# A change to a kernel

A Trainium2 kernel in raw Bass. Each change is traced through the code before it is run; then its result is given, and at the end why.

## The inputs

The reference program's inputs, by name, type and shape:

~~~text
x: float32 [6250, 256]
src: int32 [100000]
dst: int32 [100000]
L0_gnn_W: float32 [256, 256]
L0_gnn_bias: float32 [256]
L0_mix_Wqkv: float32 [256, 768]
L0_mix_Wproj: float32 [256, 256]
L0_mix_bproj: float32 [256]
L0_mix_ln_g: float32 [256]
L0_mix_ln_b: float32 [256]
L0_mix_Wg1: float32 [256, 64]
L0_mix_bg1: float32 [64]
L0_mix_Wg2: float32 [64, 256]
L0_mix_bg2: float32 [256]
L0_ffn_attention_mask: float32 [8, 1, 1, 512]
L0_ffn_wr: float32 [256, 1]
L0_ffn_br: float32 [1]
L0_ffn_w1: float32 [256, 1024]
L0_ffn_b1: float32 [1024]
L0_ffn_w2: float32 [1024, 256]
L0_ffn_b2: float32 [256]
~~~

## The kernel

This version passes the check below. Parts that the changes do not touch are left out, as marked.

~~~python
import itertools
import struct
from contextlib import ExitStack, contextmanager
import concourse.bass as bass
from concourse import mybir
F32 = mybir.dt.float32
BF16 = mybir.dt.bfloat16
F16 = mybir.dt.float16
I32 = mybir.dt.int32
ALU = mybir.AluOpType
ACT = mybir.ActivationFunctionType
AX = mybir.AxisListType
NODES, C, EDGES = 6250, 256, 100000
# ... lines 14 to 20 stand in the diff
KEEP = NODES // 2 - 1
EPS = 1e-5
TILE = 128
COLS = 1024
LOGF = 10
NB = 34
GROUP = 2
GEDGE = GROUP * TILE
ROUND = NB // GROUP
HOTS = 8
NOH = HOTS * GROUP
# ... lines 32 to 41 stand in the diff
NOROW, NOWIN, BASE = 127, 63, 0x20000000
EMPTY = struct.unpack("<f", struct.pack("<I", BASE | NOWIN << COLBITS + ROWBITS | NOROW << COLBITS))[0]
PART = 2 * C
# ... lines 45 to 50 left out
COARSE = 6
STEPS = 3, 6
# ... lines 53 to 65 stand in the diff
NXL = NW // XCH
EARLY = 768
KT_BANK = (4, 5)
EARLY_LOG = 8
SPRAY = 112
SPILL = 4
def gps_layer(nc, x, src, dst, W, bias, Wqkv, Wproj, bproj, ln_g, ln_b, Wg1, bg1, Wg2, bg2,
# ... lines 73 to 75 left out
    with ctx:
        def sb(name, shape, dt=F32):
            return ctx.enter_context(nc.sbuf_tensor(name, shape, dt))
        def sem(name):
            return ctx.enter_context(nc.semaphore(name))
        bank = [ctx.enter_context(nc.psum_tensor(f"bank{i}", [128, 512], F32)) for i in range(8)]
# ... lines 82 to 87 left out
        keyA = sb("keyA", [128, COLS])
        keyB = sb("keyB", [128, COLS])
        col_of = sb("col_of", [128, COLS], I32)
        row_of = sb("row_of", [128, COLS])
        e_int = keyB[0:EP, 0:EC].bitcast(I32)
        gath = sb("gath", [128, NB, PART], F16)
        qkv = gath[:, NB - 6:NB, :].rearrange("p s c -> p (s c)").bitcast(F32).rearrange("p (c n) -> p c n", c=2)
        gath_flat = gath[0:EP, :, :].rearrange("p s c -> p (s c)").bitcast(BF16)
        hot_win = gath_flat[:, 0:NW * HCH].rearrange("p (b w j) -> p b w j", w=NW, j=RUN)
        onehot = sb("onehot", [128, NOH, 128], BF16)
# ... lines 98 to 104 stand in the diff
        x_raw = spent_all[0:P, :].rearrange("p (n c) -> p n c", n=NXR)
        iota_i = row_of[:, 0:128].bitcast(I32)
        iota_f = sb("iota_f", [128, 128])
        iota_b = sb("iota_b", [128, 128], BF16)
        part_i = sb("part_i", [128, 1], I32)
        part_f = sb("part_f", [128, 1])
        sign_i = sb("sign_i", [128, 8], I32)
        sign_t = sb("sign_t", [128, 8], I32)
        sign = sb("sign", [128, 8])
        ident = sb("ident", [128, 128])
        ident_b = sb("ident_b", [128, 128], BF16)
        lower = sb("lower", [128, 128])
        heads = sb("heads", [128, 128])
        ones = sb("ones", [128, 256])
# ... lines 119 to 122 left out
        wss = sb("wss", [128, 2])
        wsc = sb("wsc", [128, 2])
# ... lines 125 to 129 left out
        diag = WqT[:, :, :].rearrange("p a c -> p (a c)").rearrange("p (u n) -> p u n", u=4)
# ... lines 131 to 145 left out
        bn = sb("bn", [P, 2, 6])
# ... lines 147 to 149 left out
        nmr = sb("nmr", [P, NW])
        r2 = sb("r2", [P, NW])
# ... lines 152 to 168 stand in the diff
        gate_tmp = sb("gate_tmp", [128, NBLK])
        hg = gate_tmp[0:P, 2 * P:2 * P + 2 * GH].rearrange("p (j n) -> p j n", j=2)
        due_row = gate_tmp[0:1, :].bitcast(I32)
# ... lines 172 to 178 left out
        rows_h = sb("rows_h", [65, C], BF16)
# ... lines 180 to 186 left out
        ctxn = lnb_wide
# ... lines 188 to 202 left out
        hid = keyB[:, 0:HC * P].rearrange("p (k n) -> p k n", k=HC)
# ... lines 204 to 215 left out
        thr = sb("thr", [P, 2])
        want = sb("want", [P, 2])
# ... lines 218 to 226 stand in the diff
        s_xr = [sem(f"s_xr{j}") for j in range(NXR)]
        s_hself = [sem(f"s_hself{j}") for j in range(2)]
        s_xt = [sem(f"s_xt{j}") for j in range(2)]
        s_tab = [sem(f"s_tab{j}") for j in range(NPARTS)]
        s_idx = [sem(f"s_idx{j}") for j in range(len(IDX_PARTS))]
        s_x = [sem(f"s_in{j}") for j in range(NXL)]
# ... lines 233 to 241 stand in the diff
                flat = held[m // 8][:, m % 8 * 2 * P:m % 8 * 2 * P + n]
# ... lines 243 to 245 left out
        out_v = out.rearrange("(p w) c -> p w c", w=NW)
        tab_v = table.rearrange("(p w) c -> p w c", w=NW)
        out_groups = [(0, 2), (2, 5)] + [(g * 5, g * 5 + 5) for g in range(1, 9)] + [(45, 48), (48, 50)]
        row_parts = ((0, SPRAY), (SPRAY, P))
        def at_head(eng, first, end):
            return nc.Fori(first, end, engines=(eng.engine,), head_slot={eng.engine: 0})
        @contextmanager
        def counted(eng, name, first, end):
            count = eng.alloc_register(name)
            eng.reg_mov(count, first)
            nc.br(name + "_loop", engines=(eng.engine,))
            with nc.body(name + "_loop", valid_engines=(eng.engine,)):
# ... lines 258 to 260 left out
                eng.br_lt(count, end, on_true=name + "_loop", on_false=name + "_end")
            nc.switch_bb(name + "_end")
# ... lines 263 to 272 stand in the diff
                                 x_v[lo:hi, q * XCH:(q + 1) * XCH, :]).then_inc(s_x[q], 16)
# ... lines 274 to 280 left out
            for to, of in late:
                sp.dma_start(to, of).then_inc(s["wload"], 16)
            with nc.allow_non_contiguous_dma(reason="a short vector onto partitions"):
# ... lines 284 to 299 stand in the diff
                for lo, hi in row_parts:
                    sp.dma_start(tab_v[lo:hi, m, :], parts[lo:hi, n, :, :].rearrange("p a c -> p (a c)")).then_inc(s_tab[n], 16)
            for m in range(NW):
                table_rows(m)
            sp.wait_ge(s["tabs"], 1)
            sp.sem_inc(s["freed"], ROUND - LAG)
            def indices(i, part):
                lo, hi = IDX_PARTS[part]
                sp.dma_start(idx_stage[:, lo * GROUP:hi * GROUP],
                             col_of[:, bass.ds(i * NB + lo * GROUP, (hi - lo) * GROUP)]).then_inc(s_idx[part], 16)
            def landed(i, k):
# ... lines 311 to 321 stand in the diff
                for part, (lo, hi) in enumerate(IDX_PARTS):
                    for k in range(lo, hi):
# ... lines 324 to 327 left out
            for lo, hi in out_groups:
                sp.wait_ge(s["final"], hi)
# ... lines 330 to 332 left out
        def _(g):
# ... lines 334 to 344 left out
            g.affine_select(out=heads[:, :], in_=ones[:, 0:128], compare_op=ALU.is_ge, fill=0.0, base=0,
                            pattern=[[-32, 4], [0, 32]], channel_multiplier=1).then_inc(s["const2"], 1)
            g.wait_ge(s["const2"], 3)
            g.affine_select(out=heads[:, :], in_=heads[:, :], compare_op=ALU.is_ge, fill=0.0, base=31,
                            pattern=[[32, 4], [0, 32]], channel_multiplier=-1).then_inc(s["const2"], 1)
            g.tensor_copy(ident_b[:, :], ident[:, :]).then_inc(s["const2"], 1)
            g.wait_ge(s["const2"], 5)
            g.wait_ge(s["wsc"], 1)
            for o in range(2):
                g.tensor_scalar(diag[:, o, :], ident[:, :], wun[:, o:o + 1], None, ALU.mult).then_inc(s["diag"], 1)
                g.tensor_scalar(diag[:, 2 + o, :], ident[:, :], b_col[:, o:o + 1], None, ALU.mult).then_inc(s["diag"], 1)
            for m in range(NW):
                j, n = m % 2, m % NPARTS
                g.wait_ge(s["hev"], m + 1)
                g.tensor_tensor(parts[:, n, 1, :], h_s[:, j, :], parts[:, n, 0, :], ALU.subtract).then_inc(s["split"], 1)
            for n in range(NPARTS):
                g.wait_ge(s_tab[n], tab_landed(NW, n))
            g.wait_ge(s["tabs"], 1)
# ... lines 363 to 369 left out
                        g.sem_inc(s["issued"], 1)
# ... lines 371 to 376 left out
        def _(a):
            for n, free in (("zT", 1), ("gelu", 1)):
                a.sem_inc(s[n], free)
            first = [
                (W_in[:, :, :], W.rearrange("(o p) i -> p o i", p=128)),
                (qkv[:, :, :], Wqkv.rearrange("(c p) n -> p c n", p=128)),
                (Wg1_in[:, :, :], Wg1.rearrange("(c p) n -> p c n", p=128)),
# ... lines 384 to 389 stand in the diff
                a.dma_start(lng[:, :], ln_g.rearrange("(c p) -> p c", p=128)).then_inc(s["wmain"], 16)
                a.dma_start(lnb[:, :], ln_b.rearrange("(c p) -> p c", p=128)).then_inc(s["wmain"], 16)
                a.dma_start(b_col[:, :], bias.rearrange("(c p) -> p c", p=128)).then_inc(s["wmain"], 16)
                a.dma_start(bg1_t[:, :], bg1.rearrange("(p a) -> p a", a=1)).then_inc(s["wmain"], 16)
# ... lines 394 to 469 left out
            def exponents(m):
                j = m % 2
                a.wait_ge(s_xr[m % NXR], m // NXR * 16 + 16)
                if m >= 2:
                    a.wait_ge(s["ctxp"], m - 1)
                a.activation(x_n[:, j, 0:C], x_raw[:, m % NXR, :], ACT.Identity, bias=nmr[:, m:m + 1],
                             scale=rstd[:, m:m + 1]).then_inc(s["xnr"], 1)
                a.wait_ge(s["kv"], m + 1)
                a.activation(ek[:, j, :], bank[4 + j][0:P, 0:C], ACT.Exp).then_inc(s["ekv"], 1)
            def x_rows(m):
# ... lines 480 to 486 stand in the diff
            for n in range(0, MAINS_FIRST[0]):
                h_out(n)
            a.wait_ge(s["kmt"], 1)
            a.activation(row_f[:, :], bank[3][0:1, C:2 * C], ACT.Copy, scale=-1.0).then_inc(s["kmx"], 1)
# ... lines 491 to 543 left out
        def _(t):
# ... lines 545 to 548 left out
            def histogram(n):
                t.wait_ge(s["hotr"], n + 1)
                for u in range(HCH):
                    last = t.matmul(bank[3][:, 0:NW], hot_row[:, u // RUN, :, u % RUN], hot_win[:, u // RUN, :, u % RUN],
                                    start=False, stop=False, skip_group_check=True)
                last.then_inc(s["hist"], 1)
# ... lines 555 to 574 left out
            def turn(m):
                t.wait_ge(s["xn"], m + 1)
                if m >= 2:
                    t.wait_ge(s["xstore"], m - 1)
                for c in range(2):
                    last = t.transpose(bank[m % 2][:, c * P:(c + 1) * P], xn[:, m % 2, c * 128:(c + 1) * 128], ident[0:P, 0:P])
                last.then_inc(s["tp"], 1)
# ... lines 582 to 603 left out
            def gate(m):
# ... lines 605 to 610 left out
                last.then_inc(s["gps"], 1)
            turn(0)
            for m in range(NW):
                if m in HIST_AT:
                    histogram(1 + HIST_AT.index(m))
# ... lines 616 to 624 stand in the diff
                    turn_gate(m - 1)
# ... lines 626 to 632 left out
            def main(m):
# ... lines 634 to 639 left out
            def keys_of(m):
# ... lines 641 to 645 left out
                t.matmul(bank[4 + j][0:P, 0:C], ones_b[0:65, 0:P], rows_b[:, :], start=False, stop=True).then_inc(s["kv"], 1)
            def contexts(m):
                j = m % 2
                t.wait_ge(s["xnr"], m + 1)
                t.wait_ge(s["ekv"], m + 1)
                for half in range(2):
                    last = t.matmul(bank[6 + half][:, 0:C + 1], ek[:, j, half * 128:(half + 1) * 128], x_n[:, j, 0:C + 1],
# ... lines 653 to 659 stand in the diff
            t.wait_ge(s["kmaxd"], NPAIR + 1)
            for half in range(2):
                last = t.transpose(bank[3][0:1, C + half * 128:C + (half + 1) * 128], kmax[:, half:half + 1], ident[:, :])
            last.then_inc(s["kmt"], 1)
            t.wait_ge(s["gate"], NW)
            for n in range(*MAINS_FIRST):
                main(n)
# ... lines 667 to 677 stand in the diff
                for n in range(MAINS_FIRST[1] + 2 * m, MAINS_FIRST[1] + 2 * m + 2):
# ... lines 679 to 681 left out
            t.wait_ge(s["sumcp"], 2)
# ... lines 683 to 687 left out
            t.wait_ge(s["sumtc"], 1)
# ... lines 689 to 692 left out
            last.then_inc(s["vdone"], 1)
            loops = itertools.count()
# ... lines 695 to 706 stand in the diff
                    slots, hot_slots = bass.ds(q % ROUND, 1), bass.ds(made % HOTS, 1)
                    for u in range(GROUP):
# ... lines 709 to 713 left out
                            last.wait_op(s["oh"], t.lower_val(made), "sem-ge")
# ... lines 715 to 758 left out
            def window(w, j, nth, first=False, last=False):
# ... lines 760 to 766 left out
                if not first:
                    down(w - 1)
# ... lines 769 to 775 stand in the diff
            for c in range(2):
                for half in range(2):
                    last = t.matmul(bank[4][:, c * C + half * 128:c * C + (half + 1) * 128],
                                    WqT[:, half, c * 128:(c + 1) * 128], ctxn[:, half, :], start=True, stop=True)
            last.then_inc(s["wqcp"], 1)
            t.wait_ge(s["wqcd"], 1)
# ... lines 782 to 803 left out
        def _(v):
            made = [0]
            def step(ins):
# ... lines 807 to 812 stand in the diff
            step(nc.vector.tensor_copy(iota_b[:, :], iota_f[:, :]))
            step(nc.vector.tensor_copy(part_f[:, :], part_i[:, :]))
            step(nc.vector.tensor_scalar(minus_row[:, :], iota_f[:, 0:NW], -float(1 << ROWBITS), None, ALU.mult))
            step(nc.vector.tensor_scalar(part_no[:, :], part_f[:, :], float(ROUND), -float(LAG), ALU.mult, ALU.add))
            step(nc.vector.tensor_scalar(block_no[:, :], iota_f[:, 0:ROUND], part_no[:, :], None, ALU.add))
            step(nc.vector.memset(ones_b[:, :], 1.0))
# ... lines 819 to 832 stand in the diff
            step(nc.vector.tensor_copy(row_b, row_i))
# ... lines 834 to 848 stand in the diff
                v.wait_ge(s[made_of], ready)
                for k in range(3):
                    step(nc.vector.tensor_copy(rows[32 * k:32 * k + 1, :], row_f[:, :]))
                    if k < 2:
                        step(nc.vector.tensor_copy(row_part[:, :], row_f[:, :]))
                        step(nc.vector.tensor_tensor(row_f[:, :], row_f[:, :], row_part[:, :], ALU.subtract))
# ... lines 855 to 869 left out
            cur = [keyA, keyB]
            stages = [0]
            peeks = [0]
            def peek():
                n = peeks[0]
                v.wait_ge(s["kT"], n + 1)
                nc.vector.tensor_reduce(kpart[:, n, :], bank[KT_BANK[n % NB_KT]][:, 0:4 * P].rearrange("p (h n) -> p h n", h=2),
                                        AX.X, ALU.max).then_inc(s["kmaxd"], 1)
                peeks[0] += 1
            def exchange(lo_in, hi_in, lo_out, hi_out, quarters=4, open_keys=True):
                nc.vector.tensor_tensor(lo_out, lo_in, hi_in, ALU.min).then_inc(s["chain"], 1)
                nc.vector.tensor_tensor(hi_out, lo_in, hi_in, ALU.max).then_inc(s["chain"], 1)
                made[0] += 2
                v.wait_ge(s["chain"], made[0])
                cur.reverse()
                if open_keys:
                    before = stages[0]
                    stages[0] += quarters
                    if peeks[0] < NPAIR and stages[0] >= PEEK * (peeks[0] - PEEK_FROM) - PEEK_LEAD:
                        peek()
                        if peeks[0] == NPAIR:
                            v.wait_ge(s["kmaxd"], NPAIR)
                            nc.vector.tensor_reduce(kmax[:, :], kpart[:, :, :].rearrange("p i h -> p h i"), AX.X,
                                                    ALU.max).then_inc(s["kmaxd"], 1)
                    if before < KMAX_AT <= stages[0]:
                        split_row(rows_b, "kmx", 1)
                        v.sem_inc(s["kmr"], 1)
            def distance(d):
                a, b = (k[:, :].rearrange("p (n two d) -> p n two d", two=2, d=d) for k in cur)
                exchange(a[:, :, 0, :], a[:, :, 1, :], b[:, :, 0, :], b[:, :, 1, :])
            def swap_blocks():
                step(nc.vector.transpose(cur[1][:, :], cur[0][:, :]))
# ... lines 902 to 907 stand in the diff
                if e == k - 1:
                    a, b = (q.rearrange("p (n s) -> p n s", s=size) for q in (a, b))
                    back = a[:, :, size - 1:size // 2 - 1:-1] if size > 2 else a[:, :, 1:2]
                    exchange(a[:, :, 0:size // 2], back, b[:, :, 0:size // 2], b[:, :, size // 2:size],
                             (hi - lo) // 256, open_keys)
                else:
                    a, b = (q.rearrange("p (n two d) -> p n two d", two=2, d=1 << e) for q in (a, b))
                    exchange(a[:, :, 0, :], a[:, :, 1, :], b[:, :, 0, :], b[:, :, 1, :], (hi - lo) // 256, open_keys)
            local = [(k, e) for k in range(1, LOGF + 1) for e in range(k - 1, -1, -1)]
            early = [(k, e) for k, e in local if k <= EARLY_LOG]
            step(nc.vector.tensor_scalar(keyA[:, 0:EARLY], keyA[:, 0:EARLY], sign[:, 0:1], None, ALU.mult))
            def lead(lo, hi):
                for k, e in early[lo:hi]:
                    local_stage(k, e, 0, EARLY, open_keys=False)
# ... lines 922 to 935 left out
            nc.vector.tensor_tensor(b_col[:, :], b_col[:, :], wsc[:, :], ALU.mult).then_inc(s["wsc"], 1)
            def statistics():
                v.wait_ge(s["kps"], 1)
                nc.vector.tensor_tensor(bg1_t[:, :], bank[6][0:GH, 0:1], bg1_t[:, :], ALU.add).then_inc(s["bg1"], 1)
# ... lines 940 to 947 left out
                v.sem_inc(s["stats"], 1)
                step(nc.vector.tensor_tensor(nwt[:, 0, :], var[:, :], rstd[:, :], ALU.mult))
                step(nc.vector.tensor_tensor(nwt[:, 0, :], nwt[:, 0, :], rstd[:, :], ALU.mult))
# ... lines 951 to 1044 stand in the diff
            v.wait_ge(s["xnr"], NW)
# ... lines 1046 to 1057 stand in the diff
                    slots = bass.ds(made % HOTS, 1)
                    for u in range(GROUP):
# ... lines 1060 to 1063 left out
                    last.then_inc(s["oh"], 1)
# ... lines 1065 to 1086 left out
                v.sem_inc(s["issued"], 1)
                nc.vector.tensor_tensor(agg[:, :], agg[:, :], unscale[:, :], ALU.mult).then_inc(s["xh"], 1)
                v.wait_ge(s["xh"], w * 2 + 2)
                v.sem_inc(s["issued"], 1)
# ... lines 1091 to 1094 left out
                v.sem_inc(s["issued"], 1)
# ... lines 1096 to 1123 left out
            def window(w, j, nth, first=False, last=False):
                bounds = None if last else bounds_of(w + 1)
# ... lines 1126 to 1138 left out
            for half in range(2):
                last = nc.vector.scalar_tensor_tensor(ctxn[:, half, :], bank[5][:, half * 128:(half + 1) * 128], rden[:, half:half + 1],
# ... lines 1141 to 1170 left out
                nc.vector.tensor_copy(half_k[:, 1, :], sel_i[:, :]).then_inc(s["halves"], 1)
            def last_but_one():
                fed(NW - 2)
            aside = [low_part, last_but_one]
# ... lines 1175 to 1237 left out
def kernel(**inputs):
# ... lines 1239 to 1244 left out
    for name in _INS:
        a = _np.ascontiguousarray(inputs[name])
        arrays[f"in_{name}"] = a
        args.append(nc.dram_tensor(f"in_{name}", a.shape, _mybir.dt.from_np(a.dtype), kind="ExternalInput").ap())
    args.append(nc.dram_tensor("out_0", (NODES, C), _mybir.dt.float32, kind="ExternalOutput").ap())
# ... lines 1250 to 1252 left out
~~~

## The check

Each version is built for the chip and then run in the instruction-level simulator with its race detector on. The run must end, and the outputs must be finite and agree with the reference within bounds. A version can fail by a data race, a semaphore race, a deadlock, NaN or inf, wrong values, a read of memory that it has not written, or a refusal by the build. The simulator fills memory that was never written with NaN and refuses most reads of bytes that still belong to an earlier tile. The race detector takes semaphore waits and drains, with what follows from them, as order. Queue order serves between TensorE's matmuls and transposes, except in the row-tile case below; on another engine it does not order a compute instruction's write after an earlier compute instruction's read, whatever the distance. It also counts as data races, when nothing orders them, two engines on one PSUM bank and 32-partition quadrant, reads included; two matmuls from different row tiles of one tiling mode into one bank and quadrant; and two Pool instructions in which different Q7 cores both read or both write the same 16 partitions, the cores being counted from each operand's start partition. A wait on an engine's compute instruction covers its earlier compute instructions. Most reads of SBUF or PSUM bytes last written under another tensor's name are refused, padding included.

## Change 1, to the kernel above

~~~diff
--- before.py
+++ after.py
@@ -14,7 +14,11 @@
 P = 125
 NW = NODES // P
 NPAIR = NW // 2
-EP, EC = 125, EDGES // 125
+EP, GROUPS, LANES = 128, 4, 32
+EW = EDGES // EP
+SPARE = (EDGES - EP * EW) // GROUPS
+EC = 784
+assert EP * EW + GROUPS * SPARE == EDGES and SPARE <= LANES and EW < EC
 GH = C // 4
 HID = 4 * C
 HC = HID // 128
@@ -32,10 +36,13 @@
 NBLK = (EDGES + GEDGE - 1) // GEDGE
 NROUND = NBLK // ROUND
 assert NROUND * ROUND == NBLK
+PAD_ROW = NODES + 3 * NW - 1
 LAG = 2
 NXR = 4
-MERGE_DOWN_TO = {4: 3, 5: 4, 6: 6, 7: 8}
-HCH = 200
+DUE_MAX = 32000
+LEVELS_IN_GROUP = 5
+STAY_TURNED = 4
+HCH = 196
 NHIST = EC // HCH
 RUN = 4
 COLBITS, ROWBITS = 13, 7
@@ -53,13 +60,14 @@
 SEARCH = sum(STEPS)
 IDX_PARTS = ((0, 4), (4, 8), (8, 12), (12, ROUND))
 NB_KT = 2
-PEEK_FROM, PEEK, PEEK_LEAD = 7, 12, 20
+PEEK_FROM, PEEK, PEEK_LEAD = 10, 12, -15
 KMAX_AT = PEEK * (NPAIR - 1 - PEEK_FROM) + 20
-HELD = 16
-HIST_AT = (3, 9, 15)
+HELD = 24
+HIST_AT = (2, 11, 20)
 WSS_AT = 2
-KEYS_AT = 37
-FIRST_ROWS = (NB + 7) // 8
+KEYS_AT = 42
+FIRST_LANES = (NB + LANES - 1) // LANES
+USED_LANES = (NBLK * GROUP + LANES - 1) // LANES
 MAINS_FIRST = (8, 16)
 LEADS = (2, 12, 17, 22, 26)
 XCH = 10
@@ -98,7 +106,8 @@
         onehot_g = onehot[:, :, :].rearrange("p (g u) r -> p g (u r)", u=GROUP)
         gath_g = gath[:, :, :].rearrange("p (g u) c -> p g (u c)", u=GROUP)
         idx_stage = sb("idx_stage", [128, NB], I32)
-        sorted_keys = keyA
+        tile_keys = keyB
+        tiles_below = tile_keys[:, 800:800 + 2 * (NW - 1)].rearrange("p (a w) -> p a w", a=2)
         row_b = onehot[0:EP, :, :].rearrange("p a b -> p (a b)")[:, 0:EC]
         win_b = onehot[0:EP, :, :].rearrange("p a b -> p (a b)")[:, 1024:1024 + EC]
         spent_all = onehot[:, :, :].rearrange("p a b -> p (a b)").bitcast(F32)
@@ -152,17 +161,15 @@
         deg = sb("deg", [P, NW])
         norm = sb("norm", [P, NW])
         nwt = sb("nwt", [P, 3, NW])
-        cnt = spent_all[:, 0 * NW:1 * NW]
-        til = spent_all[:, 1 * NW:2 * NW]
-        til_i = spent_all[:, 2 * NW:3 * NW].bitcast(I32)
-        scan = spent_all[:, 5 * NW:6 * NW]
         first_block = sb("first_block", [1, NW], I32)
         end_block = sb("end_block", [1, NW], I32)
+        made_row = sb("made_row", [1, NW], I32)
+        bound_row = sb("bound_row", [128, NW])
+        lane_i = sb("lane_i", [128, 1], I32)
         visits_due = sb("visits_due", [128, ROUND], I32)
         minus_row = sb("minus_row", [128, NW])
         block_no = sb("block_no", [128, ROUND])
         part_no = sb("part_no", [128, 1])
-        starts_upto = row_of[:, 0:ROUND * (NW - 1)].rearrange("p (k w) -> p k w", w=NW - 1)
         xn = sb("xn", [P, 2, C])
         h_s = sb("h_s", [P, 2, C])
         parts = sb("parts", [P, NPARTS, 2, C], F16)
@@ -218,9 +225,9 @@
         tmp1 = nwt[:, 0, 0:LEVELS]
         above = nwt[:, 1, 0:LEVELS + 1]
         coef = spent[:, 10 * NW:11 * NW]
-        names = ("edges wload wmain const const2 wtp wev hotr hist stats normd rowsh wss wsc diag nwt bn bna bg1 kps cntp chain sortd "
-                 "keyp tabs final issued outs xn tp hid main hgv gtp ghT gps gate hev split xstore "
-                 "moved kT kmaxd cntd kmt kmx kmr kv ekv xnr ctxp sumcp sumtp sumtc vdone ctxn wqcp wqcd oh arrived visits freed due duerow selfused "
+        names = ("edges wload wmain const const2 wtp wev hotr hist stats normd rowsh wss wsc diag nwt bn bna bg1 kps cntp chain "
+                 "counted tabs final issued outs xn tp hid main hgv gtp ghT gps gate hev split xstore "
+                 "moved kT kmaxd cntd kmt kmx kmr kv ekv xnr ctxp sumcp sumtp sumtc vdone ctxn wqcp wqcd pads oh arrived visits freed due duerow selfused "
                  "op og pp xb xm sum xh low x1 st nt zed ge zwt ztp zT hp gelu yp yv base halves csum").split()
         s = {n: sem("s_" + n) for n in names}
         s_slot = [sem(f"s_slot{j}") for j in range(NB)]
@@ -233,9 +240,12 @@
         def tab_landed(m, n):
             return 32 * len(range(n, m, NPARTS))
         block = ctx.enter_context(nc.Block())
-        src_v = src.rearrange("(p j) -> p j", p=EP)
-        dst_v = dst.rearrange("(p j) -> p j", p=EP)
+        src_v, dst_v = (of[0:EP * EW].rearrange("(p j) -> p j", p=EP) for of in (src, dst))
+        src_s, dst_s = (of[EP * EW:EDGES].rearrange("(g p a) -> g p a", g=GROUPS, a=1) for of in (src, dst))
         held = [of[:, :, :].rearrange("p a c -> p (a c)") for of in (w1_sb, w2_sb)]
+        held_at = (NW * HCH // 2 + 63) // 64 * 64
+        held.append(gath[:, :, :].rearrange("p s c -> p (s c)").bitcast(F32)[:, held_at:held_at + 8 * 2 * P])
+        assert held_at + 8 * 2 * P <= (NB - 6) * C
         def turned_x(m, ahead=1):
             n = ahead * 2 * P
             if m < HELD:
@@ -263,10 +273,10 @@
         @block.sync
         def _(sp):
             halves = ((0, SPRAY), (SPRAY, P))
-            for lo, hi in halves:
-                sp.dma_start(e_int[lo:hi, :], src_v[lo:hi, :]).then_inc(s["edges"], 16)
-            for lo, hi in halves:
-                sp.dma_start(col_of[lo:hi, 0:EC], dst_v[lo:hi, :]).then_inc(s["edges"], 16)
+            for lo, hi in ((0, SPRAY), (SPRAY, EP)):
+                sp.dma_start(e_int[lo:hi, 0:EW], src_v[lo:hi, :]).then_inc(s["edges"], 16)
+            for lo, hi in ((0, SPRAY), (SPRAY, EP)):
+                sp.dma_start(col_of[lo:hi, 0:EW], dst_v[lo:hi, :]).then_inc(s["edges"], 16)
             for q in range(NXL):
                 for lo, hi in halves:
                     sp.dma_start(big_g[lo:hi, q * XCH:(q + 1) * XCH, :],
@@ -284,16 +294,13 @@
                 sp.dma_start(b1_sb[:, :], b1.rearrange("(c p) -> p c", p=128)).then_inc(s["wload"], 16)
             sp.wait_ge(s["hist"], NHIST + 1)
             sp.wait_ge(s["xstore"], HELD)
-            for n in range(2):
+            for n in range(HELD // 8):
                 sp.dma_start(big_t[:, n * 8:(n + 1) * 8, 0:2 * P],
                              held[n][:, 0:8 * 2 * P].rearrange("p (w c) -> p w c", w=8)).then_inc(s["moved"], 16)
-            sp.wait_ge(s["moved"], 32)
+            sp.wait_ge(s["moved"], 16 * (HELD // 8))
             sp.wait_ge(s["kT"], HELD // 2)
             sp.dma_start(w1_sb[:, :, :], w1.rearrange("(c p) n -> p c n", p=128)).then_inc(s["wload"], 16)
             sp.dma_start(w2_sb[:, :, :], w2.rearrange("(c p) n -> p c n", p=128)).then_inc(s["wload"], 16)
-            sp.wait_ge(s["due"], 1)
-            sp.wait_ge(s["gate"], NW)
-            sp.dma_start(due_row[0:1, :].rearrange("a (i k) -> a i k", k=ROUND), visits_due[0:NROUND, :]).then_inc(s["duerow"], 16)
             def table_rows(m):
                 n = m % NPARTS
                 sp.wait_ge(s["split"], m + 1)
@@ -311,11 +318,14 @@
                 for j in range(k * GROUP, (k + 1) * GROUP):
                     sp.wait_ge(s_slot[j], i * 16 + 16)
                 sp.sem_inc(s["arrived"], 1)
-                due = sp.value_load(due_row[0:1, bass.ds(i * ROUND + k, 1)], min_val=1, max_val=NBLK + 2 * NW + HOTS)
+                due = sp.value_load(due_row[0:1, bass.ds(i * ROUND + k, 1)], min_val=1, max_val=DUE_MAX)
                 sp.wait_ge(s["visits"], due)
                 sp.sem_inc(s["freed"], 1)
             for part in range(len(IDX_PARTS)):
                 indices(0, part)
+            sp.wait_ge(s["due"], 1)
+            sp.wait_ge(s["gate"], NW)
+            sp.dma_start(due_row[0:1, :].rearrange("a (i k) -> a i k", k=ROUND), visits_due[0:NROUND, :]).then_inc(s["duerow"], 16)
             sp.wait_ge(s["tabs"], 2)
             sp.wait_ge(s["duerow"], 16)
             with at_head(nc.sync, 0, NROUND - 1) as i:
@@ -384,6 +394,10 @@
                 (Wg2_b[0:GH, :], Wg2),
                 (Wg2_b[GH:GH + 1, :], bg2.rearrange("(a n) -> a n", a=1)),
             ]
+            a.wait_ge(s["pads"], 2)
+            for to, of in ((e_int, src_s), (col_of, dst_s)):
+                for g in range(GROUPS):
+                    a.dma_start(to[g * LANES:g * LANES + SPARE, EW:EW + 1], of[g, :, :]).then_inc(s["edges"], 16)
             for to, of in first:
                 a.dma_start(to, of).then_inc(s["wmain"], 16)
             with nc.allow_non_contiguous_dma(reason="two short vectors onto partitions"):
@@ -480,7 +494,7 @@
                 if m >= NXR:
                     a.wait_ge(s["xnr"], m - NXR + 1)
                 a.dma_start(x_raw[:, m % NXR, :], x_v[:, m, :]).then_inc(s_xr[m % NXR], 16)
-            a.wait_ge(s["due"], 1)
+            a.wait_ge(s["hotr"], NHIST)
             for m in range(NXR):
                 x_rows(m)
             a.wait_ge(s["normd"], 1)
@@ -616,9 +630,6 @@
                 if m == HIST_AT[2]:
                     t.matmul(bank[3][:, 0:NW], ident_b[:, :], zeros_b[:, 0:NW], start=False, stop=True,
                              skip_group_check=True).then_inc(s["hist"], 1)
-                if m == HIST_AT[2] + 2:
-                    t.wait_ge(s["nwt"], 1)
-                    t.matmul(bank[3][:, 64:64 + NW], ones[0:P, 0:128], deg[:, :], start=True, stop=True).then_inc(s["cntp"], 1)
                 if m + 1 < NW:
                     turn(m + 1)
                 if m:
@@ -653,7 +664,7 @@
                                     start=m == 0, stop=m == NW - 1, skip_group_check=True)
                 last.then_inc(s["ctxp"], 1)
             t.wait_ge(s["xstore"], NW)
-            t.wait_ge(s["moved"], 32)
+            t.wait_ge(s["moved"], 16 * (HELD // 8))
             t.wait_ge(s["rowsh"], 1)
             for n in range(0, MAINS_FIRST[0]):
                 main(n)
@@ -667,11 +678,9 @@
             t.wait_ge(s["kmr"], 1)
             for m in range(NW):
                 if m == KEYS_AT:
-                    t.wait_ge(s["sortd"], 1)
-                    for b in range(COLS // 128):
-                        last = t.transpose(bank[2 + b // 4][:, (b % 4) * 128:(b % 4 + 1) * 128],
-                                           sorted_keys[:, b * 128:(b + 1) * 128], ident[:, :])
-                    last.then_inc(s["keyp"], 1)
+                    t.wait_ge(s["counted"], 1)
+                    t.matmul(bank[3][:, 64:64 + 2 * (NW - 1)], heads[:, :], tiles_below[:, :, :].rearrange("p a w -> p (a w)"),
+                             start=True, stop=True).then_inc(s["cntp"], 1)
                 keys_of(m)
                 if m:
                     contexts(m - 1)
@@ -695,12 +704,13 @@
             def sums(w, j, nth):
                 first = t.value_load(first_block[0:1, bass.ds(w, 1)], min_val=0, max_val=NBLK - 1)
                 end = t.value_load(end_block[0:1, bass.ds(w, 1)], min_val=1, max_val=NBLK)
+                before = t.value_load(made_row[0:1, bass.ds(w, 1)], min_val=1, max_val=DUE_MAX)
                 t.wait_ge(s_hself[j], nth * 16 + 16)
                 t.wait_ge(s["x1"], w + 1)
                 t.matmul(bank[0][:, 0:PART], ident_b[0:P, :], hself[:, j, :],
                          start=True, stop=False, skip_group_check=True).then_inc(s["selfused"], 1)
                 with counted(t, f"sums{next(loops)}", first, end) as (q, upto):
-                    made = q + (2 * w + 1)
+                    made = q + before
                     for value in (made, q % ROUND, made % HOTS):
                         t.compute_val(value)
                     t.wait_ge(s["arrived"], upto)
@@ -769,7 +779,7 @@
                 if not last:
                     project(w + 1)
             t.wait_ge(s["wload"], 16 * 8)
-            t.wait_ge(s["tabs"], 2)
+            t.wait_ge(s["due"], 1)
             t.wait_ge(s["hev"], NW)
             sums(0, 0, 0)
             t.wait_ge(s["ctxn"], 1)
@@ -807,6 +817,8 @@
                 made[0] += 1
                 ins.then_inc(s["chain"], 1)
                 v.wait_ge(s["chain"], made[0])
+            nc.vector.memset(e_int[:, EW:EC], PAD_ROW).then_inc(s["pads"], 1)
+            nc.vector.memset(col_of[:, EW:EC], 0).then_inc(s["pads"], 1)
             v.wait_ge(s["const"], 6)
             step(nc.vector.memset(hgT[GH:GH + 1, :, :], 1.0))
             step(nc.vector.tensor_copy(iota_f[:, :], iota_i[:, :]))
@@ -819,14 +831,18 @@
             step(nc.vector.memset(rows_b[:, :], 0.0))
             step(nc.vector.memset(rows_h[:, :], 0.0))
             step(nc.vector.tensor_scalar(sign_t[:, :], iota_f[:, 0:8], -1.0, 0.0, ALU.add, ALU.max))
-            step(nc.vector.tensor_tensor(sign_i[:, :], part_i[:, :].to_broadcast([128, 8]), sign_t[:, :], ALU.logical_shift_right))
+            step(nc.vector.tensor_scalar(lane_i[:, :], part_i[:, :], LANES - 1, None, ALU.bitwise_and))
+            step(nc.vector.tensor_tensor(sign_i[:, :], lane_i[:, :].to_broadcast([128, 8]), sign_t[:, :], ALU.logical_shift_right))
             step(nc.vector.tensor_scalar(sign_t[:, :], sign_i[:, :], 1, None, ALU.logical_shift_right))
             step(nc.vector.tensor_tensor(sign_t[:, 1:8], sign_t[:, 1:8], sign_i[:, 1:8], ALU.bitwise_xor))
             step(nc.vector.tensor_copy(sign_t[:, 0:1], sign_i[:, 0:1]))
             step(nc.vector.tensor_scalar(sign_t[:, :], sign_t[:, :], 1, None, ALU.bitwise_and))
             step(nc.vector.tensor_copy(sign[:, :], sign_t[:, :]))
             step(nc.vector.tensor_scalar(sign[:, :], sign[:, :], -2.0, 1.0, ALU.mult, ALU.add))
-            v.wait_ge(s["edges"], 64)
+            bound_i = bound_row[:, :].bitcast(I32)
+            step(nc.vector.tensor_copy(bound_i, iota_f[:, 1:NW + 1]))
+            step(nc.vector.tensor_scalar(bound_i, bound_i, COLBITS + ROWBITS, BASE, ALU.logical_shift_left, ALU.bitwise_or))
+            v.wait_ge(s["edges"], 16 * (4 + 2 * GROUPS))
             step(nc.vector.tensor_copy(keyA[0:EP, 0:EC], e_int))
             row_i = row_of[0:EP, 0:EC].bitcast(I32)
             step(nc.vector.tensor_scalar(row_i, keyA[0:EP, 0:EC], 1.0 / NW, -0.49, ALU.mult, ALU.add))
@@ -834,15 +850,16 @@
             step(nc.vector.scalar_tensor_tensor(keyA[0:EP, 0:EC], row_i, -float(NW), keyA[0:EP, 0:EC], ALU.mult, ALU.add))
             step(nc.vector.tensor_copy(win_b, keyA[0:EP, 0:EC]))
             step(nc.vector.tensor_copy(e_int, keyA[0:EP, 0:EC]))
-            def histogram(n, between=None):
+            def histogram(n, between=()):
                 if n:
                     v.wait_ge(s["hist"], n)
                 wins, rows = (of[:, n * HCH:(n + 1) * HCH].rearrange("p (b j) -> p b j", j=RUN) for of in (win_b, row_b))
                 for w in range(NW):
                     nc.vector.tensor_scalar(hot_win[:, :, w, :], wins, float(w), None, ALU.is_equal)
                 for r in range(P):
-                    if between and r == P // 2:
-                        between()
+                    for at, aside in between:
+                        if at == r:
+                            aside()
                     last = nc.vector.tensor_scalar(hot_row[:, :, r, :], rows, float(r), None, ALU.is_equal)
                 last.then_inc(s["hotr"], 1)
             def split_row(rows, made_of, ready):
@@ -902,6 +919,9 @@
                 cur.reverse()
             def turn(m):
                 step(nc.vector.tensor_scalar(cur[0][:, :], cur[0][:, :], sign[:, m:m + 1], None, ALU.mult))
+            def turn_upper_half():
+                upper = cur[0][:, :].rearrange("p (n l) -> p n l", l=LANES)[:, :, LANES // 2:LANES]
+                step(nc.vector.tensor_scalar(upper, upper, -1.0, None, ALU.mult))
             def local_stage(k, e, lo, hi, open_keys=True):
                 size = 1 << k
                 a, b = (q[:, lo:hi] for q in cur)
@@ -951,94 +971,113 @@
                 step(nc.vector.tensor_scalar(nwt[:, 0, :], nwt[:, 0, :], EPS, None, ALU.add))
                 inverse_sqrt(r2[:, :], nwt[:, 0, :], nwt[:, 1, :])
                 v.sem_inc(s["stats"], 1)
-            histogram(1, between=statistics)
-            lead(LEADS[0], LEADS[1])
+            histogram(1, between=((P // 2, statistics),))
+            lead(LEADS[0], LEADS[0] + 5)
             peek()
-            histogram(2, between=peek)
+            lead(LEADS[0] + 5, LEADS[1])
+            histogram(2, between=((0, peek), (41, peek), (83, peek)))
             peek()
             split_row(rows_h, "wtp", 1)
             v.sem_inc(s["rowsh"], 1)
             lead(LEADS[1], LEADS[2])
+            histogram(3, between=((0, peek), (31, peek), (62, peek), (93, peek)))
             peek()
-            lead(LEADS[2], LEADS[3])
-            histogram(3, between=peek)
-            peek()
-            lead(LEADS[3], LEADS[4])
-            peek()
+            lead(LEADS[2], LEADS[4])
+            assert peeks[0] == PEEK_FROM
+            for k, e in early[LEADS[4]:]:
+                local_stage(k, e, 0, EARLY)
             v.wait_ge(s["hist"], NHIST + 1)
             nc.vector.tensor_copy(deg[:, :], bank[3][0:P, 0:NW]).then_inc(s["nwt"], 1)
             v.wait_ge(s["nwt"], 1)
             step(nc.vector.tensor_scalar(nwt[:, 0, :], deg[:, :], 1.0, None, ALU.add))
             inverse_sqrt(norm[:, :], nwt[:, 0, :], nwt[:, 1, :])
             v.sem_inc(s["normd"], 1)
-            for k, e in early[LEADS[4]:]:
-                local_stage(k, e, 0, EARLY)
-            v.wait_ge(s["cntp"], 1)
-            nc.vector.tensor_copy(cnt[:, :], bank[3][:, 64:64 + NW]).then_inc(s["cntd"], 1)
-            v.wait_ge(s["cntd"], 1)
-            step(nc.vector.tensor_tensor_scan(scan[:, :], ones[:, 0:NW], cnt[:, :], 0.0, ALU.mult, ALU.add))
-            step(nc.vector.tensor_scalar(til_i[:, :], scan[:, :], 1.0 / GEDGE, 0.5 / GEDGE - 1.0, ALU.mult, ALU.add))
-            step(nc.vector.tensor_copy(til[:, :], til_i[:, :]))
-            step(nc.vector.tensor_scalar(til[:, :], til[:, :], 0.0, float(NBLK - 2), ALU.max, ALU.min))
-            step(nc.vector.memset(first_block[:, 0:1], 0))
-            step(nc.vector.tensor_copy(first_block[:, 1:NW], til[0:1, 0:NW - 1]))
-            step(nc.vector.tensor_scalar(end_block[:, :], til[0:1, :], 2.0, None, ALU.add))
-            step(nc.vector.tensor_tensor(starts_upto[:, :, :],
-                                         block_no[:, :].rearrange("p (k n) -> p k n", n=1).to_broadcast([128, ROUND, NW - 1]),
-                                         til[:, 0:NW - 1].rearrange("p (n w) -> p n w", n=1).to_broadcast([128, ROUND, NW - 1]),
-                                         ALU.is_ge))
-            step(nc.vector.tensor_reduce(til[:, 0:ROUND], starts_upto[:, :, :], AX.X, ALU.add))
-            step(nc.vector.scalar_tensor_tensor(til[:, 0:ROUND], til[:, 0:ROUND], 2.0, block_no[:, :], ALU.mult, ALU.add))
-            nc.vector.tensor_scalar(visits_due[:, :], til[:, 0:ROUND], float(1 + HOTS), None, ALU.add).then_inc(s["due"], 1)
             step(nc.vector.tensor_scalar(keyA[:, EARLY:COLS], keyA[:, EARLY:COLS], sign[:, 0:1], None, ALU.mult))
             few = [(k, e) for k, e in early if 1 << k <= EC - EARLY]
-            assert len(few) % 2 == 1 and cur[0] is keyA
+            assert len(few) % 2 == 0 and cur[0] is keyA
             for k, e in few:
                 local_stage(k, e, EARLY, EC, open_keys=False)
             tail = COLS - (EC - EARLY)
-            step(nc.vector.tensor_tensor(keyA[:, EARLY:EC], keyB[:, EARLY:EC], keyA[:, tail:COLS], ALU.min))
-            step(nc.vector.tensor_tensor(keyA[:, tail:COLS], keyB[:, EARLY:EC], keyA[:, tail:COLS], ALU.max))
-            cur.reverse()
+            step(nc.vector.tensor_tensor(keyB[:, tail:COLS], keyA[:, EARLY:EC], keyA[:, tail:COLS], ALU.max))
+            step(nc.vector.tensor_tensor(keyA[:, EARLY:EC], keyA[:, EARLY:EC], keyA[:, tail:COLS], ALU.min))
+            step(nc.vector.tensor_copy(keyA[:, tail:COLS], keyB[:, tail:COLS]))
             for k, e in local[len(early):]:
                 local_stage(k, e, 0, COLS)
-            for m in range(1, 8):
-                turn(m)
-                if m >= 7:
-                    a, b = cur
-                    step(nc.vector.tensor_tensor(b[0:64, :], a[0:64, :], a[64:128, :], ALU.min))
-                    step(nc.vector.tensor_tensor(b[64:128, :], a[0:64, :], a[64:128, :], ALU.max))
-                    cur.reverse()
-                if m >= 6:
-                    a, b = cur
-                    for q in (0, 64):
-                        step(nc.vector.tensor_tensor(b[q:q + 32, :], a[q:q + 32, :], a[q + 32:q + 64, :], ALU.min))
-                        step(nc.vector.tensor_tensor(b[q + 32:q + 64, :], a[q:q + 32, :], a[q + 32:q + 64, :], ALU.max))
-                    cur.reverse()
-                swap_blocks()
-                for e in range(min(m, 5) - 1, -1, -1):
+            for m in range(1, LEVELS_IN_GROUP + 1):
+                if m > STAY_TURNED:
+                    assert m == LEVELS_IN_GROUP
+                    turn_upper_half()
+                else:
+                    turn(m)
+                    swap_blocks()
+                for e in range(m - 1, -1, -1):
                     distance(1 << e)
-                swap_blocks()
-                for e in range(LOGF - 1, MERGE_DOWN_TO.get(m, 0) - 1, -1):
+                if m < STAY_TURNED:
+                    swap_blocks()
+                for e in range(LOGF - 1, (4 if m >= STAY_TURNED else -1), -1):
                     distance(1 << e)
             assert peeks[0] == NPAIR and stages[0] > KMAX_AT
-            assert cur[0] is sorted_keys
-            v.sem_inc(s["sortd"], 1)
-            v.wait_ge(s["keyp"], 1)
-            spare = cur[1]
-            keys_f = spare[:, :].rearrange("q (b p) -> q b p", b=8)
-            keys_i = spare[:, :].bitcast(I32).rearrange("q (b p) -> q b p", b=8)
-            col_b = col_of[:, :].rearrange("q (p b) -> q b p", b=8)
-            for lo, hi in ((0, FIRST_ROWS), (FIRST_ROWS, 128)):
-                for h in range(2):
-                    step(nc.vector.tensor_copy(keys_f[:, h * 4:(h + 1) * 4, lo:hi],
-                                               bank[2 + h][:, :].rearrange("q (b p) -> q b p", b=4)[:, :, lo:hi]))
-                nc.vector.tensor_scalar(col_b[:, :, lo:hi], keys_i[:, :, lo:hi], (1 << COLBITS) - 1, None,
+            assert cur[0] is tile_keys
+            other = cur[1]
+            keys_t = tile_keys[:, :].bitcast(I32).rearrange("q (f l) -> q l f", l=LANES)
+            col_t = col_of[:, :].rearrange("q (l f) -> q l f", f=LANES)
+            other_t = other[:, :].bitcast(I32).rearrange("q (l f) -> q l f", f=LANES)
+            for lo, hi in ((0, FIRST_LANES), (FIRST_LANES, USED_LANES)):
+                nc.vector.tensor_scalar(col_t[:, lo:hi, :], keys_t[:, lo:hi, :], (1 << COLBITS) - 1, None,
                                         ALU.bitwise_and).then_inc(s["tabs"], 1)
-            step(nc.vector.tensor_scalar(cur[0][:, :].bitcast(I32).rearrange("q (b p) -> q b p", b=8), keys_i, COLBITS,
+            step(nc.vector.tensor_scalar(other_t[:, 0:USED_LANES, :], keys_t[:, 0:USED_LANES, :], COLBITS,
                                          (1 << ROWBITS + 6) - 1, ALU.logical_shift_right, ALU.bitwise_and))
-            nc.vector.tensor_copy(row_of[:, :].rearrange("q (p b) -> q b p", b=8),
-                                  cur[0][:, :].bitcast(I32).rearrange("q (b p) -> q b p", b=8)).then_inc(s["tabs"], 1)
+            nc.vector.tensor_copy(row_of[:, 0:USED_LANES * LANES],
+                                  other[:, 0:USED_LANES * LANES].bitcast(I32)).then_inc(s["tabs"], 1)
             v.wait_ge(s["tabs"], 3)
+            step(nc.vector.transpose(other[:, :], tile_keys[:, :]))
+            ends_of = tile_keys[:, 904:904 + 2 * LANES].rearrange("p (a f) -> p a f", a=2)
+            below = tile_keys[:, 0:(NW - 1) * LANES // 2].bitcast(BF16).rearrange("p (w f) -> p w f", f=LANES)
+            for n, side in ((0, ALU.max), (1, ALU.min)):
+                step(nc.vector.tensor_reduce(ends_of[:, n, :], other[:, :].rearrange("p (f l) -> p f l", l=LANES), AX.X, side))
+            for n in range(2):
+                step(nc.vector.tensor_tensor(below[:, :, :],
+                                             ends_of[:, n:n + 1, :].to_broadcast([128, NW - 1, LANES]),
+                                             bound_row[:, 0:NW - 1].rearrange("p (w n) -> p w n", n=1).to_broadcast([128, NW - 1, LANES]),
+                                             ALU.is_lt))
+                last = nc.vector.tensor_reduce(tiles_below[:, n, :], below[:, :, :], AX.X, ALU.add)
+                if n == 0:
+                    step(last)
+            last.then_inc(s["counted"], 1)
+            v.wait_ge(s["cntp"], 1)
+            tiles = other[:, 0:2 * (NW - 1)].rearrange("p (a w) -> p a w", a=2)
+            step(nc.vector.tensor_copy(tiles, bank[3][:, 64:64 + 2 * (NW - 1)].rearrange("p (a w) -> p a w", a=2)))
+            for half in (64, 32):
+                for n, side in ((0, ALU.min), (1, ALU.max)):
+                    step(nc.vector.tensor_tensor(tiles[0:half, n, :], tiles[0:half, n, :], tiles[half:2 * half, n, :], side))
+            begin, end, shared, upto, whole = (tile_keys[0:LANES, n * 64:n * 64 + NW] for n in range(5))
+            whole_i = whole[:, 0:NW - 1].bitcast(I32)
+            step(nc.vector.tensor_scalar(whole_i, tiles[0:LANES, 0, :], 0.5, -0.25, ALU.mult, ALU.add))
+            step(nc.vector.memset(begin[:, 0:1], 0.0))
+            step(nc.vector.tensor_scalar(begin[:, 1:NW], whole_i, float(NBLK - 1), None, ALU.min))
+            step(nc.vector.tensor_scalar(whole_i, tiles[0:LANES, 1, :], 0.5, 0.25, ALU.mult, ALU.add))
+            step(nc.vector.memset(end[:, NW - 1:NW], float(NBLK)))
+            step(nc.vector.tensor_scalar(end[:, 0:NW - 1], whole_i, float(NBLK), None, ALU.min))
+            step(nc.vector.scalar_tensor_tensor(end[:, :], begin[:, :], 1.0, end[:, :], ALU.add, ALU.max))
+            step(nc.vector.tensor_tensor(shared[:, 0:NW - 1], end[:, 0:NW - 1], begin[:, 1:NW], ALU.subtract))
+            step(nc.vector.tensor_tensor_scan(upto[:, 0:NW - 1], ones[0:LANES, 0:NW - 1], shared[:, 0:NW - 1], 0.0, ALU.mult, ALU.add))
+            step(nc.vector.tensor_copy(first_block[:, :], begin[0:1, :]))
+            step(nc.vector.tensor_copy(end_block[:, :], end[0:1, :]))
+            step(nc.vector.memset(made_row[:, 0:1], 1))
+            step(nc.vector.tensor_scalar(made_row[:, 1:NW], upto[0:1, 0:NW - 1], 1.0, None, ALU.add))
+            begun = other[0:LANES, 128:128 + ROUND * (NW - 1)].rearrange("p (k w) -> p k w", w=NW - 1)
+            sums_due = other[0:LANES, 0:ROUND]
+            step(nc.vector.tensor_tensor(begun,
+                                         block_no[0:LANES, :].rearrange("p (k n) -> p k n", n=1).to_broadcast([LANES, ROUND, NW - 1]),
+                                         begin[:, 1:NW].rearrange("p (n w) -> p n w", n=1).to_broadcast([LANES, ROUND, NW - 1]),
+                                         ALU.is_ge))
+            step(nc.vector.tensor_tensor(begun, begun,
+                                         shared[:, 0:NW - 1].rearrange("p (n w) -> p n w", n=1).to_broadcast([LANES, ROUND, NW - 1]),
+                                         ALU.mult))
+            step(nc.vector.tensor_reduce(sums_due, begun, AX.X, ALU.add))
+            nc.vector.scalar_tensor_tensor(visits_due[0:LANES, :], sums_due, float(1 + HOTS), block_no[0:LANES, :],
+                                           ALU.add, ALU.add).then_inc(s["due"], 1)
+            v.wait_ge(s["due"], 1)
             for n in ("x1", "og", "yv"):
                 v.sem_inc(s[n], 1)
             v.sem_inc(s["xm"], 2)
@@ -1046,12 +1085,13 @@
             loops = itertools.count()
             def bounds_of(m):
                 return (v.value_load(first_block[0:1, bass.ds(m, 1)], min_val=0, max_val=NBLK - 1),
-                        v.value_load(end_block[0:1, bass.ds(m, 1)], min_val=1, max_val=NBLK))
+                        v.value_load(end_block[0:1, bass.ds(m, 1)], min_val=1, max_val=NBLK),
+                        v.value_load(made_row[0:1, bass.ds(m, 1)], min_val=1, max_val=DUE_MAX))
             def hots(m, bounds):
-                first, end = bounds
+                first, end, before = bounds
                 row_base = minus_row[:, bass.ds(m, 1)]
                 with counted(v, f"hots{next(loops)}", first, end) as (q, upto):
-                    made = q + (2 * m + 1)
+                    made = q + before
                     for value in (made, made % HOTS, q * GROUP):
                         v.compute_val(value)
                     v.wait_ge(s["visits"], made)
~~~

### Trace

1. The hunks in order.
- Shapes: EP=128, EW=781, SPARE=8, EC=784, HCH=196. New HELD=24, HIST_AT, KEYS_AT, PEEK values and lane counts.
- Views: `tile_keys`=keyB, `tiles_below` at words 800..897. `cnt`, `til`, `scan` and `starts_upto` go; `made_row`, `bound_row` and `lane_i` come.
- Semaphores: sortd and keyp go; counted and pads come.
- Edge views, and a third `held` piece in gath.
- SP: edge loads, moved to 48, due_row load placed later.
- ACT: spare edge DMAs; x_rows gated by hotr.
- TensorE: degree matmul removed, bank 3 count matmul at m=42, `made_row` load, due wait.
- Vector: pads, lane signs, bounds, histogram asides, sort within 32-partition groups, tile counts, visit table.

2. Edges. 128*781=99968, leaving 32, so 8 per group. Vector memsets columns 781..783 of `e_int` and `col_of`, and ACT waits `pads` 2 before writing column 781 on eight partitions per group. SP writes 0..780 only. Increments: SP gives 4*16 and ACT 8*16, total 192 = `16 * (4 + 2 * GROUPS)`. Only the full count is waited for, so completion order does not matter. The spare DMA has a last dimension of one element, outside the allowance block; the source is eight consecutive words, and nothing printed refuses it.

3. Pad value. PAD_ROW=6399 gives 127.98-0.49=127.49, hence row 127, window 49. Histogram rows run to 124, so pads are not counted. In a one-hot they land on PSUM row 127, beyond P=125.

4. Held x. hot_win takes 50*196=9800 bf16, which is 4900 words. held_at=(4963//64)*64=4928, ending at 6928, below qkv at 7168. SP moves three pieces after hist 5 and xstore 24, then waits moved 48 and kT 12 before table rows. The gathers that overwrite gath come on Pool after s_tab, which SP's table rows raise, so both the move and the reads for kT are behind them.

5. Can the histogram and peeks deadlock? histogram(1) has no peek, and TensorE needs hotr 2 at m=2. hotr 3 at m=11 follows peeks 0..3, needing four pairs (windows 0..7). hotr 4 at m=20 follows nine peeks, needing windows 0..17; those indices precede m=20. The kT issue lines are left out, but with two banks the kmaxd needed before m=11 and m=20 is supplied by peeks inside the very histogram awaited. Then one more peek makes ten, matching the assert.

6. Later peeks. Early stages 26..35 give 30 units, opening pairs 10 (at 15) and 11 (at 27), windows up to 23; neither names normd. Later: 19*4=76, then cross-lane exchanges 11+12+13+9+10=55, 220 units. Total 326. The last peek is due at 183 and KMAX_AT is 12*14+20=188. Both are reached.

7. Buffer parity. 36 early exchanges end on keyA; `few` has 10, again keyA. The tail then stays in keyA: max goes to keyB, min in place, copy back. Next 19 exchanges, then m=1..5 flip 13, 14, 15, 10, 10. 19+62=81 is odd, so keyB is current and `cur[0] is tile_keys` holds. Signs: bit 4 marks lanes 16..31, which is what `turn_upper_half` negates in the transposed layout.

8. Incomplete sort: may real edges fall past tile 781? From m=4 the merge stops at e=5, leaving 32-element tiles unsorted. In the last merge each half group has one mixed tile per threshold. Lanes 0..15 hold 16*781+8=12504 real edges: 390 tiles and 24. Lanes 16..31 hold 12496: 390 and 16. A strand holds at most 390+390+2=782 real edges, so tiles 0..781 contain them all. That is NBLK*GROUP=782. The concern does not survive the count.

9. Windows across groups. Max below a bound counts full tiles; min below it counts touched tiles. heads sums each group's 32 partitions. The folds take min for begins and max for ends across groups. Rounding 0.5t-0.25 gives floor(t/2) (1 gives 0, 2 gives 1); 0.5t+0.25 gives the ceiling. The folds' two SBUF inputs start in different quadrants; each is a step with a wait before the next Vector instruction. That meets the Trainium skill's condition that only a later instruction without a wait can hang. The removed partition-crossing min/max in the passing version had the same operand form, and it built.

10. Visit numbers. made = q+1+sum of earlier (end_v-begin_(v+1)), exactly the count of earlier sums plus one. Since begin_0=0, the first is 1. For block b the last visiting window is the largest with begin<=b, and `visits_due` sums `shared` over those starts, adding b+9. Lag block -2 gives 7, above min_val 1. Lanes 0..22 serve the 23 rounds.

11. Space inside views. `below` takes 49*32/2=784 words, before 800; `ends_of` runs 904..967. `begun` ends at 128+833=961. Overwrites of keyB follow the waited transpose, and the overwrites of keyA from the transpose on follow `tabs` 3.

12. PSUM bank 3. The removed TensorE wait on nwt ordered the read of deg before later writes. Does anything replace it? kmt waits kmaxd 26, and Vector reaches peek 12 only after that read, so kmt is ordered. The bodies of main and the kT issue are left out, so their bank is not asserted. The count matmul at m=42 follows `counted`, and also kmr, hence ACT's row_f read. Vector reads it after cntp.

13. Indices and due. FIRST_LANES=2 covers tiles 0..63, enough for round 0's 34; SP waits tabs 2 before later rounds, and 25 lanes cover 800 columns. SP issues the first indices before waiting due, which depends on Vector and m=42, not on a later SP action. TensorE's wait changes from tabs 2 to due, later on Vector, and covers first_block, end_block and made_row.

14. x_raw. ACT may now load once hotr reaches 4, after row_b and win_b are last read. The former users `cnt` and `til` of spent_all are gone; Vector's one-hots still wait xnr 50.

15. No printed line yields a failure. The riskiest access is the tile cut at 782 after the partial merge, closed by `USED_LANES`/NBLK against the 390+390+2 bound. Next is the deg read whose TensorE wait was removed, closed for kmt by kmaxd. The residual risk lies in the left-out main, kT and key-fill code. The forecast is a pass.

Verdict before the run: it passes the check (chance of passing: 73 in 100).

### Result

The version deadlocked.

~~~text
DeadlockException: Deadlock detected!
simulate(): machine quiescent with 5 timeline(s) still parked — deadlock:
  Core 0: PE waits for SP, SP waits for PE.
  The program has branches, so an instruction said to be still to come may never run.
  Core 0: PE is stuck at I-8051 (FusedRegOps, just before kernel.py:719): s_arrived (Sem159) is 40 and must be >= 41. SP I-254 (EventSemaphore, just before kernel.py:321) adds 1 on each pass of its loop, and SP is stuck in that loop at I-380; 33 more instructions would add to it.
  Core 0: SP is stuck at I-380 (EventSemaphore, just before kernel.py:321): s_visits (Sem160) is 59 and must be >= 61. PE I-5238 (Matmult, kernel.py:719) adds 1 on each pass of its loop, and PE is stuck in that loop at I-8051; 2 more instructions would add to it.
  Core 0: DVE is stuck at I-7548 (EventSemaphore, just before kernel.py:1124): s_sum (Sem170) is 4 and must be >= 5. PE I-5240 (Matmult, kernel.py:726) adds 1 on each pass of its loop, and PE is stuck in that loop at I-8051; 2 more instructions would add to it.
  Core 0: ACT is stuck at I-2666 (EventSemaphore, just before kernel.py:542): s_sum (Sem170) is 4 and must be >= 5. PE I-5240 (Matmult, kernel.py:726) adds 1 on each pass of its loop, and PE is stuck in that loop at I-8051; 2 more instructions would add to it.
  Core 0: PL is stuck at I-1060 (EventSemaphore, just before kernel.py:382): s_freed (Sem161) is 54 and must be >= 55. SP I-271 (EventSemaphore, just before kernel.py:321) adds 1 on each pass of its loop, and SP is stuck in that loop at I-380; 33 more instructions would add to it.
~~~

## Trying a fix

PE needs `s_arrived` 41, so it is about to sum block 40. SP has signalled 40 arrivals, the last of them block 39, and waits in `landed` for block 39-LAG=37 to be used up: `s_visits` must reach 61 and is 59. By `visits_due`, 61=37+9+15, so 15 shared sums are due by block 37. Likely, with 8 credits in `s_visits`, PE has done 51 sums and `made` is 52 at q=40, so `before` is 12 and only 11 are behind it. A window beginning by block 37 therefore follows the one that still needs block 40. Step 9's min for `begin` and max for `end`, taken over groups with unequal counts, widen this overlap. SP can deliver `end`-1 only if `shared` is at most LAG+1, here 3. A repair must let SP run further before it waits. `LAG` shifts both the credit and the table.

~~~diff
--- before.py
+++ after.py
@@ -38,5 +38,5 @@
 assert NROUND * ROUND == NBLK
 PAD_ROW = NODES + 3 * NW - 1
-LAG = 2
+LAG = 8
 NXR = 4
 DUE_MAX = 32000
~~~

With LAG=8 an overlap of nine blocks is deliverable. Random group counts near the middle differ by roughly three to five 64-edge steps, plus mixed tiles and rounding, so about seven is expected. `freed` starts at 9, and landing block b permits b-8+17, so the slots still suffice. The earliest due is -8+9=1, which equals `min_val`. The left-out Pool loop may assume a longer lead, and a later fault may still be hidden; both weigh moderately. Chance of passing: 82 in 100.

The patched version passed the check.

The pass confirms that more LAG removes the stall for these edges; it does not show the largest `shared`, and nothing was run on a chip. The patch cures the fault within `shared` <= 9, but no line caps `shared`. The try's eight initial credits and its worry about the Pool loop rest on left-out lines. Its sentence that a repair must let SP run further is too strict: a bound of LAG+1 on `shared` would also remove the stall. It gives up lead: `freed` starts at 9, not 15. At LAG=8 the first due is already `min_val` 1, so LAG has no more room there.

## Why change 1 failed

PE must finish window w before window w+1 revisits their shared blocks, while SP will not announce a block until the one LAG+1 places earlier has had its last visit. So end(w) - begin(w+1) must not exceed LAG+1. In the starting kernel one global order gave `til` and `til`+2, an overlap of at most 2. These are real semaphore waits, so a chip given the same edges would hang too (not run).

The trace in hindsight. Step 10 went wrong by omission. It checked "made = q+1+sum of earlier (end_v-begin_(v+1))" and `visits_due`, and both are correct numberings, but it never asked how large one term may be beside LAG. Step 9 stated the minimum and maximum fold without measuring the spread. Step 13 asked only when the due table is ready, not whether SP can announce a window's last block before waiting on its shared first one.

The printed lines sufficed to see the risk: LAG stayed 2 with nothing to cap `shared`. A group holds 25000 edges. For evenly random edges, near a tenth of the windows the count below a boundary has a deviation of about 47, against 32 edges per tile and 64 per block. A four-group range of about two deviations, plus partial tiles and block rounding, makes four shared blocks plausible. Near the middle the deviation is about 79, so a margin taken from the first stall alone could fall short later. Step 15 ranked the 782 cut as riskiest and missed this flow-control limit. The parity and peek counts of steps 6 and 7 hold.

To carry over. When a change replaces a global order by per-group orders, bound the overlap of consecutive consumer ranges and compare it with how far the producer may run ahead before it waits; here that limit was LAG+1 blocks.
